# A change to a kernel

A Trainium2 kernel in raw Bass. Each change is traced through the code before it is run; then its result is given, and at the end why.

## The inputs

The reference program's inputs, by name, type and shape:

~~~text
x: float32 [16, 256, 256]
cond_1024: float32 [16, 256]
L0_cond_conv_b: float32 [256]
L0_cond_Wp: float32 [256, 128]
L0_cond_bp: float32 [128]
L0_cond_Ws: float32 [256, 64]
L0_cond_bs: float32 [64]
L0_cond_A_log: float32 [64]
L0_cond_dt_log: float32 [64]
L0_cond_Wo: float32 [64, 256]
L0_cond_bo: float32 [256]
L1_cond_Wx: float32 [256, 256]
L1_cond_Wh: float32 [256, 256]
L1_cond_b: float32 [256]
~~~

## The kernel

This version passes the check below.

~~~python
import concourse.bass as bass
from concourse import mybir
from contextlib import ExitStack
FP32 = mybir.dt.float32
BF16 = mybir.dt.bfloat16
ACT = mybir.ActivationFunctionType
ALU = mybir.AluOpType
SQUARE_SCALE = 0.5188665390014648
LOG1P = [(-0.042396362870931625, 0.8761447668075562), (-0.7386612892150879, 0.7267640233039856),
         (-1.2038626670837402, 0.11630015820264816), (0.5237411260604858, 0.29748833179473877)]
class Chunk:
    def __init__(self, lap, at):
        self.lap, self.at = lap, at
    def __add__(self, d):
        return Chunk(self.lap, self.at + d)
    def count(self, per_chunk, plus):
        v = per_chunk * self.at + plus
        return v if isinstance(self.lap, int) else self.lap * (4 * per_chunk) + v
    def laps(self, per_lap, plus=0):
        v = per_lap * (self.at // 4 + 1 + plus)
        return v if isinstance(self.lap, int) else self.lap * per_lap + v
    @property
    def slot(self):
        return self.at % 4
    @property
    def pair(self):
        return self.at % 2
def build(nc, x, cond, conv_b, Wp, bp, Ws, bs, A_log, dt_log, Wo, bo, Wx, Wh, b, out):
    B, L, D = x.shape
    N = Ws.shape[1]
    TAPS = B
    P = 128
    HALVES = D // P
    STEPS = 16
    COLS = STEPS * B
    CHUNKS = L // STEPS
    RING = 4
    HALO = (TAPS - 1) * B
    TILE_T = P // B
    TILES = COLS // P
    BH = B // 2
    POOL_TAPS = 8
    PE_TAPS = {1: (6, 4), 2: (3, 3)}
    FIRST_POOL_TAPS = {1: (4, 4), 2: (5, 5)}
    PRODUCT_BUFFERS = 4
    FIRST_LOOPED, LAPS = 1, 3
    assert CHUNKS == FIRST_LOOPED + RING * LAPS + 3 and 2 * N == P and TILES == 2 and HALVES == 2
    ctx = ExitStack()
    with ctx:
        def sb(name, shape, dt=FP32):
            return ctx.enter_context(nc.sbuf_tensor(name, shape, dt))
        def sem(name):
            return ctx.enter_context(nc.semaphore(name))
        most_diagonals = max(max(n) for n in PE_TAPS.values())
        Wp_sb = sb("Wp_sb", [P, HALVES, 2 * N])
        Ws_sb = sb("Ws_sb", [P, HALVES, N])
        Wx_sb = sb("Wx_sb", [P, HALVES, D])
        Wh_sb = sb("Wh_sb", [P, HALVES, D])
        diagonals = sb("diagonals", [P, HALVES, most_diagonals, P])
        Wo_bo = sb("Wo_bo", [N + 1, D])
        Wo_boT = sb("Wo_boT", [P, HALVES, N + 1])
        Wox = sb("Wox", [N + 1, D])
        b_row = sb("b_row", [N + 1, D])
        cond_rows = sb("cond_rows", [B + 1, D])
        bp_row = sb("bp_row", [1, 2 * N])
        n_rows = sb("n_rows", [3, N])
        columns = sb("columns", [P, HALVES * (TAPS + 1) + 4])
        taps = columns[:, 0:HALVES * (TAPS + 1)].rearrange("p (h k) -> p h k", h=HALVES)
        conv_bT = taps[:, :, TAPS]
        after = HALVES * (TAPS + 1)
        bp_col = columns[:, after:after + 1]
        bs_col = columns[:, after + 1:after + 2]
        logs = columns[:, after + 2:after + 4]
        warm = sb("warm", [P, len(LOG1P)])
        logs_abs = sb("logs_abs", [P, 2])
        logs_exp = sb("logs_exp", [P, 2])
        logs_squares = sb("logs_squares", [P, len(LOG1P), 2])
        logs_sp = sb("logs_sp", [P, 2])
        dt_A = sb("dt_A", [P, 1])
        decay = sb("decay", [P, 1])
        decays = sb("decays", [P, BH, STEPS])
        ident = sb("ident", [P, P])
        x_rows = sb("x_rows", [P, RING, TILES, D])
        x_again = sb("x_again", [P, RING, TILES, D])
        xT = sb("xT", [P, HALVES, HALO + RING * COLS])
        products = sb("products", [P, PRODUCT_BUFFERS, COLS])
        pool_conv = sb("pool_conv", [P, 2, HALVES, COLS])
        conv = sb("conv", [P, 2, HALVES, COLS])
        z_abs = sb("z_abs", [P, BH, STEPS])
        z_exp = sb("z_exp", [P, BH, STEPS])
        z_squares = sb("z_squares", [P, len(LOG1P), BH, STEPS])
        z_relu = sb("z_relu", [P, BH, STEPS])
        shifts = sb("shifts", [P, len(LOG1P)])
        u_sb = sb("u_sb", [P, BH, STEPS])
        c_tanh = sb("c_tanh", [P, BH, STEPS])
        drive = sb("drive", [P, BH, STEPS])
        state = sb("state", [P, 2, BH, STEPS])
        yT = sb("yT", [N + 1, RING, COLS])
        hT = sb("hT", [P, RING, HALVES, COLS])
        out_rows = sb("out_rows", [P, RING, D])
        BANK = 512
        psum = ctx.enter_context(nc.psum_tensor("psum", [P, 8 * BANK], FP32))
        rec_ps = [psum[:, 2 * q * BANK:2 * (q + 1) * BANK].rearrange("p (m n) -> p m n", m=HALVES)
                  for q in range(2)]
        xt_ps, proj_ps, *out_ps = [psum[:, q * BANK:(q + 1) * BANK] for q in range(4, 8)]
        w_in = {n: sem("in_" + n) for n in ("Wp", "Ws", "Wx", "Wh", "Wo", "bo", "b", "cond", "conv_b", "vectors")}
        rows_in = [sem(f"rows_in{r}") for r in range(RING)]
        again_in = [sem(f"again_in{r}") for r in range(RING)]
        cleared = sem("cleared")
        ident_ready = sem("ident_ready")
        taps_ps_ready = sem("taps_ps_ready")
        vectors_ps_ready = sem("vectors_ps_ready")
        vectors_ready = sem("vectors_ready")
        shifts_ready = sem("shifts_ready")
        diagonals_ready = sem("diagonals_ready")
        diagonal_sums = sem("diagonal_sums")
        taps_ready = sem("taps_ready")
        WoT_ps_ready = sem("WoT_ps_ready")
        WoT_ready = sem("WoT_ready")
        Wox_ps_ready = sem("Wox_ps_ready")
        Wox_copied = sem("Wox_copied")
        Wox_ready = sem("Wox_ready")
        consts = sem("consts")
        logs_act = sem("logs_act")
        xt_ps_ready = sem("xt_ps_ready")
        xt_ready = sem("xt_ready")
        halo_ready = sem("halo_ready")
        pool_step = sem("pool_step")
        product_ready = sem("product_ready")
        pool_base = [sem(f"pool_base{h}") for h in range(HALVES)]
        conv_step = [sem(f"conv_step{h}") for h in range(HALVES)]
        conv_ready = [sem(f"conv_ready{h}") for h in range(HALVES)]
        proj_ready = sem("proj_ready")
        abs_ready = sem("abs_ready")
        exp_ready = sem("exp_ready")
        squares_ready = sem("squares_ready")
        relu_ready = sem("relu_ready")
        u_ready = sem("u_ready")
        tanh_ready = sem("tanh_ready")
        tail_step = sem("tail_step")
        y_ready = sem("y_ready")
        mm_ready = sem("mm_ready")
        h_ready = sem("h_ready")
        out_ps_ready = sem("out_ps_ready")
        out_ready = sem("out_ready")
        stored = [sem(f"stored{r}") for r in range(RING)]
        block = ctx.enter_context(nc.Block())
        CLEARED = 4
        FIRST_AT = dict(project=3, transposes=0, evacuate=2, absolutes=5, exponential=6, squares={7: (0, 1), 8: (2, 3)},
                        relus=9, inputs=10, tanhs=11,
                        tail={7: (0,), 8: (1,), 9: (2,), 10: (3, 4), 11: (5, 6), 12: (7, 8), 13: (9,)})
        USUAL_AT = dict(project=0, transposes=4, evacuate=6, absolutes=2, exponential=3,
                        squares={4: (0,), 5: (1,), 6: (2,), 7: (3,)}, relus=8, inputs=9, tanhs=10,
                        tail={5: (0,), 6: (1,), 7: (2,), 8: (3,), 9: (4,), 10: (5,), 11: (6, 7), 12: (8, 9)})
        CARRIED = 7
        CHAIN = len(LOG1P) + 4
        def windows(eng, window):
            for w in range(FIRST_LOOPED):
                window(Chunk(0, w), w)
            with eng.Fori(0, LAPS) as lap:
                for w in range(RING):
                    window(Chunk(lap, FIRST_LOOPED + w), None)
            for w in range(CHUNKS - 3, CHUNKS):
                window(Chunk(0, w), w)
        PRODUCTS = HALVES * POOL_TAPS
        SUMS = HALVES * (POOL_TAPS - 1)
        FIRST_SUMS = sum(FIRST_POOL_TAPS[1]) + sum(FIRST_POOL_TAPS[2])
        def is_early(c):
            return isinstance(c.lap, int) and c.at in PE_TAPS
        def sums_before(c, h, k):
            if is_early(c):
                first = sum(FIRST_POOL_TAPS[1]) * (c.at - 1) + sum(FIRST_POOL_TAPS[c.at][:h]) + k - PE_TAPS[c.at][h]
                return lambda plus: first + plus
            return lambda plus: (c + -3).count(SUMS, FIRST_SUMS + h * (POOL_TAPS - 1) + k - 1 + plus)
        def product_slot(c, h, k):
            return sums_before(Chunk(0, c.at), h, k)(0) % PRODUCT_BUFFERS
        def dve_first(c, h):
            return PE_TAPS[c.at][h] + FIRST_POOL_TAPS[c.at][h] if is_early(c) else POOL_TAPS
        def dve_taps_before(c, h, k):
            steps = [TAPS - 1] + [TAPS - dve_first(Chunk(0, n), h) - 1 for n in PE_TAPS]
            if is_early(c):
                return sum(steps[:c.at]) + k - dve_first(c, h)
            return (c + -3).count(TAPS - POOL_TAPS - 1, sum(steps) + k - POOL_TAPS)
        def stores_before(c):
            v = 16 * (c.at // 2 + 1)
            return v if isinstance(c.lap, int) else c.lap * (16 * RING // 2) + v
        def exists(w, ahead):
            return w is None or 0 <= w + ahead < CHUNKS
        def rows_of(t, c, j):
            first = c.count(STEPS, TILE_T * j)
            return t[:, bass.ds(first, TILE_T), :].rearrange("b t d -> t b d")
        @block.sync
        def _(sp):
            def load(dst, c, done):
                for j in range(TILES):
                    sp.dma_start(dst[:, c.slot, j, :], rows_of(x, c, j)).then_inc(done[c.slot], 16)
            sp.dma_start(cond_rows[0:B, :], cond).then_inc(w_in["cond"], 16)
            load(x_rows, Chunk(0, 0), rows_in)
            load(x_rows, Chunk(0, 1), rows_in)
            sp.dma_start(Wh_sb[:, :, :], Wh.rearrange("(k p) n -> p k n", p=P)).then_inc(w_in["Wh"], 16)
            sp.dma_start(Ws_sb[:, :, :], Ws.rearrange("(k p) n -> p k n", p=P)).then_inc(w_in["Ws"], 16)
            sp.dma_start(Wo_bo[0:N, :], Wo).then_inc(w_in["Wo"], 16)
            sp.dma_start(Wx_sb[:, :, :], Wx.rearrange("(k p) n -> p k n", p=P)).then_inc(w_in["Wx"], 16)
            load(x_rows, Chunk(0, 2), rows_in)
            sp.dma_start(Wp_sb[:, :, :], Wp.rearrange("(k p) n -> p k n", p=P)).then_inc(w_in["Wp"], 16)
            def load_chunk(c):
                sp.wait_ge(xt_ps_ready, c.count(1, -RING + 1))
                load(x_rows, c, rows_in)
                sp.wait_ge(out_ready, c.count(TILES, -(RING - 1) * TILES))
                load(x_again, c, again_in)
            for n in range(RING):
                if n == RING - 1:
                    load(x_rows, Chunk(0, n), rows_in)
                load(x_again, Chunk(0, n), again_in)
            with sp.Fori(0, CHUNKS // RING - 1) as lap:
                for n in range(RING):
                    load_chunk(Chunk(lap, RING + n))
            for k in range(RING):
                sp.wait_ge(stored[k], 16 * (CHUNKS // 2 + 1))
        @block.gpsimd
        def _(pool):
            pool.memset(ident[:, :], 0.0).then_inc(ident_ready, 1)
            for i, (shift, _) in enumerate(LOG1P):
                pool.memset(shifts[:, i:i + 1], shift).then_inc(shifts_ready, 1)
            pool.wait_ge(ident_ready, 1)
            pool.affine_select(out=ident[:, :], in_=ident[:, :], compare_op=ALU.not_equal, fill=1.0,
                               base=0, pattern=[[-1, P]], channel_multiplier=1).then_inc(ident_ready, 1)
            pool.dma_start(bp_row[:, :], bp.rearrange("(o n) -> o n", o=1)).then_inc(w_in["vectors"], 16)
            for row, v in enumerate((bs, A_log, dt_log)):
                pool.dma_start(n_rows[row:row + 1, :], v.rearrange("(o n) -> o n", o=1)).then_inc(w_in["vectors"], 16)
            pool.dma_start(Wo_bo[N:N + 1, :], bo.rearrange("(o n) -> o n", o=1)).then_inc(w_in["bo"], 16)
            def add_taps(c, h, k, first=1):
                p = sums_before(c, h, k)
                pool.wait_ge(product_ready, p(1))
                if k > first:
                    pool.wait_ge(pool_step, p(0))
                else:
                    pool.wait_ge(pool_base[h], c.count(1, 0))
                acc = pool_conv[:, c.pair, h, :]
                ins = pool.tensor_tensor(acc, acc, products[:, product_slot(c, h, k), :], ALU.add)
                ins.then_inc(pool_step, 1)
            pool.wait_ge(taps_ready, 1)
            pool.wait_ge(ident_ready, 2)
            for h in range(HALVES):
                n = max(PE_TAPS[c][h] for c in PE_TAPS)
                pool.tensor_tensor(diagonals[:, h, 0:n, :], ident[:, :].unsqueeze(1).broadcast_to([P, n, P]),
                                   taps[:, h, 0:n].unsqueeze(2).broadcast_to([P, n, P]),
                                   ALU.mult).then_inc(diagonals_ready, 1)
            pool.dma_start(b_row[N:N + 1, :], b.rearrange("(o n) -> o n", o=1)).then_inc(w_in["b"], 16)
            for n in PE_TAPS:
                for h in range(HALVES):
                    for k in range(FIRST_POOL_TAPS[n][h]):
                        add_taps(Chunk(0, n), h, PE_TAPS[n][h] + k, PE_TAPS[n][h])
            def window(c, w):
                if exists(w, 3):
                    for h in range(HALVES):
                        for k in range(1, POOL_TAPS):
                            add_taps(c + 3, h, k)
            windows(pool, window)
        packed = [(0, slice(0, N)), (1, slice(N, P))]
        def unpacked(ap, half):
            return ap.rearrange("p (t b) -> p b t", b=B)[:, half * BH:(half + 1) * BH, :]
        @block.scalar
        def _(act):
            act.dma_start(cond_rows[B:B + 1, :], conv_b.rearrange("(o n) -> o n", o=1)).then_inc(w_in["conv_b"], 16)
            act.wait_ge(shifts_ready, len(LOG1P))
            nc.scalar.activation(warm[:, :], shifts[:, :], ACT.Exp)
            act.wait_ge(taps_ps_ready, 1)
            nc.scalar.activation(columns[:, 0:after], out_ps[0][:, 0:after], ACT.Copy).then_inc(taps_ready, 1)
            def store(c, j):
                k = 2 * c.pair + j
                act.wait_ge(out_ready, c.count(TILES, j + 1))
                act.dma_start(rows_of(out, c, j), out_rows[:, k, :]).then_inc(stored[k], 16)
            def evacuate(c, h):
                if h == 0:
                    act.wait_ge(xt_ps_ready, c.count(1, 1))
                first = HALO + COLS * c.slot
                nc.scalar.activation(xT[:, h, first:first + COLS], xt_ps[:, h * COLS:(h + 1) * COLS],
                                     ACT.Copy).then_inc(xt_ready, 1)
            def history(c, h):
                act.wait_ge(xt_ready, c.count(HALVES, h + 1))
                end = HALO + COLS * RING
                nc.scalar.activation(xT[:, h, 0:HALO], xT[:, h, end - HALO:end], ACT.Copy).then_inc(halo_ready, 1)
            def from_diagonals(n, h):
                act.wait_ge(diagonal_sums, (n - 1) * HALVES + h + 1)
                nc.scalar.activation(pool_conv[:, n % 2, h, :], rec_ps[1][:, h, (n - 1) * COLS:n * COLS], ACT.Identity,
                                     bias=conv_bT[:, h:h + 1]).then_inc(pool_base[h], 1)
            def multiply(c, h, k):
                at = HALO + COLS * c.slot + (k - TAPS + 1) * B
                src = xT[:, h, at:at + COLS]
                weight = taps[:, h, k:k + 1]
                if k == 0:
                    act.wait_ge(xt_ready, c.count(HALVES, h + 1))
                    if c.slot == 0 and c.at >= RING:
                        act.wait_ge(halo_ready, c.laps(HALVES, -1))
                    act.wait_ge(conv_ready[h], c.count(1, -1))
                    nc.scalar.activation(pool_conv[:, c.pair, h, :], src, ACT.Identity, scale=weight,
                                         bias=conv_bT[:, h:h + 1]).then_inc(pool_base[h], 1)
                    return
                if is_early(c) and k == PE_TAPS[c.at][h]:
                    act.wait_ge(xt_ready, c.count(HALVES, h + 1))
                if not (c.at == 1 and is_early(c) and sums_before(c, h, k)(0) < PRODUCT_BUFFERS):
                    act.wait_ge(pool_step, sums_before(c, h, k)(1 - PRODUCT_BUFFERS))
                nc.scalar.activation(products[:, product_slot(c, h, k), :], src, ACT.Copy,
                                     scale=weight).then_inc(product_ready, 1)
            FIRST_PRODUCTS = [(n, h, PE_TAPS[n][h] + k) for n in PE_TAPS for h in range(HALVES)
                              for k in range(FIRST_POOL_TAPS[n][h])]
            FIRST_PRODUCTS += [(3, i // POOL_TAPS, i % POOL_TAPS) for i in range(PRODUCTS - CARRIED)]
            def multiply_first(first, end):
                for n, h, k in FIRST_PRODUCTS[first:end]:
                    multiply(Chunk(0, n), h, k)
            def absolutes(c):
                act.wait_ge(proj_ready, c.count(1, 1))
                if c.at >= 1:
                    act.wait_ge(y_ready, c.count(2, 0))
                for half, rows in packed:
                    nc.scalar.activation(z_abs[rows, :, :], unpacked(proj_ps[0:N, 0:COLS], half), ACT.Abs,
                                         bias=bp_col[0:N, :]).then_inc(abs_ready, 1)
            def exponential(c):
                act.wait_ge(abs_ready, c.count(2, 2))
                nc.scalar.activation(z_exp[:, :, :], z_abs[:, :, :], ACT.Exp, scale=-1.0).then_inc(exp_ready, 1)
            def squares(c, factors):
                if 0 in factors:
                    act.wait_ge(exp_ready, c.count(1, 1))
                for i in factors:
                    nc.scalar.activation(z_squares[:, i, :, :], z_exp[:, :, :], ACT.Square, scale=SQUARE_SCALE,
                                         bias=shifts[:, i:i + 1]).then_inc(squares_ready, 1)
            def relus(c):
                for half, rows in packed:
                    nc.scalar.activation(z_relu[rows, :, :], unpacked(proj_ps[0:N, 0:COLS], half), ACT.Relu,
                                         bias=bp_col[0:N, :]).then_inc(relu_ready, 1)
            def inputs(c):
                for half, rows in packed:
                    nc.scalar.activation(u_sb[rows, :, :], unpacked(proj_ps[0:N, COLS:2 * COLS], half),
                                         ACT.Identity, bias=bs_col[0:N, :]).then_inc(u_ready, 1)
            def tanhs(c):
                for half, rows in packed:
                    last = nc.scalar.activation(c_tanh[rows, :, :], unpacked(proj_ps[N:P, 0:COLS], half),
                                                ACT.Tanh, bias=bp_col[N:P, :])
                    last.then_inc(tanh_ready, 1)
            evacuate(Chunk(0, 0), 0)
            evacuate(Chunk(0, 0), 1)
            act.wait_ge(taps_ready, 1)
            nc.scalar.activation(hT[:, RING - 1, :, COLS - B:COLS], taps[:, :, 0:TAPS], ACT.Copy).then_inc(h_ready, 1)
            evacuate(Chunk(0, 1), 0)
            evacuate(Chunk(0, 1), 1)
            act.wait_ge(vectors_ps_ready, 1)
            nc.scalar.activation(columns[:, after:], out_ps[1][:, 0:4], ACT.Copy).then_inc(vectors_ready, 1)
            act.wait_ge(vectors_ready, 1)
            nc.scalar.activation(logs_abs[:, :], logs, ACT.Abs).then_inc(logs_act, 1)
            act.wait_ge(logs_act, 1)
            nc.scalar.activation(logs_exp[:, :], logs_abs[:, :], ACT.Exp, scale=-1.0).then_inc(logs_act, 1)
            act.wait_ge(logs_act, 2)
            for i in range(len(LOG1P)):
                nc.scalar.activation(logs_squares[:, i, :], logs_exp[:, :], ACT.Square, scale=SQUARE_SCALE,
                                     bias=shifts[:, i:i + 1]).then_inc(logs_act, 1)
            multiply_first(0, 4)
            from_diagonals(1, 0)
            inputs(Chunk(0, 0))
            act.wait_ge(WoT_ps_ready, 1)
            nc.scalar.activation(Wo_boT[:, :, :], out_ps[1][:, 4:4 + HALVES * (N + 1)].rearrange("p (k n) -> p k n", k=HALVES),
                                 ACT.Copy).then_inc(WoT_ready, 1)
            multiply_first(4, 6)
            from_diagonals(1, 1)
            absolutes(Chunk(0, 0))
            exponential(Chunk(0, 0))
            squares(Chunk(0, 0), (0, 1, 2, 3))
            relus(Chunk(0, 0))
            multiply_first(6, 7)
            evacuate(Chunk(0, 2), 0)
            evacuate(Chunk(0, 2), 1)
            tanhs(Chunk(0, 0))
            multiply_first(7, 8)
            act.wait_ge(Wox_ps_ready, 1)
            nc.scalar.activation(Wox[:, :], out_ps[0][0:N + 1, 0:D], ACT.Copy).then_inc(Wox_copied, 1)
            multiply_first(8, 10)
            from_diagonals(2, 0)
            multiply_first(10, 11)
            from_diagonals(2, 1)
            multiply_first(11, 12)
            FIRST_PRODUCTS_AT = [2, 2, 1, 1, 1, 1, 1, 1, 1, 1, 1, 1, 1, 0, 0, 0]
            BEFORE = 12
            assert BEFORE + sum(FIRST_PRODUCTS_AT) == len(FIRST_PRODUCTS)
            def window(c, w):
                for s in range(STEPS):
                    act.wait_ge(mm_ready, c.count(STEPS, s + 1))
                    cols = slice(s * B, (s + 1) * B)
                    nc.scalar.activation(hT[:, c.slot, :, cols], rec_ps[c.pair][:, :, cols], ACT.Tanh).then_inc(h_ready, 1)
                    at = FIRST_AT if w == 0 else USUAL_AT
                    if exists(w, 1):
                        n = c + 1
                        if s == at["absolutes"]:
                            absolutes(n)
                        if s == at["exponential"]:
                            exponential(n)
                        squares(n, at["squares"].get(s, ()))
                        if s == at["relus"]:
                            relus(n)
                        if s == at["inputs"]:
                            inputs(n)
                        if s == at["tanhs"]:
                            tanhs(n)
                    if w == 0:
                        multiply_first(BEFORE + sum(FIRST_PRODUCTS_AT[:s]), BEFORE + sum(FIRST_PRODUCTS_AT[:s + 1]))
                    elif exists(w, 2) and s < CARRIED - 1:
                        for i in range(PRODUCTS - CARRIED + (s + 1 if s else 0), PRODUCTS - CARRIED + s + 2):
                            multiply(c + 2, i // POOL_TAPS, i % POOL_TAPS)
                    if exists(w, 3):
                        if s - at["evacuate"] in (0, 1):
                            evacuate(c + 3, s - at["evacuate"])
                        if w != 0 and s >= CARRIED:
                            multiply(c + 3, (s - CARRIED) // POOL_TAPS, (s - CARRIED) % POOL_TAPS)
                        if (c + 3).slot == RING - 1 and s in (14, 15):
                            history(c + 3, s - 14)
                    if exists(w, -1) and s == 11:
                        store(c + -1, 1)
                    if exists(w, -1) and s == 1:
                        store(c + -1, 0)
            windows(act, window)
            store(Chunk(0, CHUNKS - 1), 0)
            store(Chunk(0, CHUNKS - 1), 1)
        @block.tensor
        def _(pe):
            def transposes(c, j):
                if j == 0:
                    pe.wait_ge(rows_in[c.slot], c.laps(16 * TILES))
                    if c.at >= 1:
                        pe.wait_ge(xt_ready, c.count(HALVES, 0))
                for h in range(HALVES):
                    last = nc.tensor.transpose(xt_ps[:, h * COLS + j * P:h * COLS + (j + 1) * P],
                                               x_rows[:, c.slot, j, h * P:(h + 1) * P], ident[:, :])
                if j == TILES - 1:
                    last.then_inc(xt_ps_ready, 1)
            def xT_of(c, h):
                first = HALO + COLS * c.slot
                return xT[:, h, first:first + COLS]
            def diagonal_taps(n, h):
                pe.wait_ge(diagonals_ready, h + 1)
                pe.wait_ge(xt_ready, n * HALVES + h + 1)
                if n > 1:
                    pe.wait_ge(pool_base[h], n - 1)
                for k in range(PE_TAPS[n][h]):
                    at = HALO + n * COLS + (k - TAPS + 1) * B
                    last = nc.tensor.matmul(rec_ps[1][:, h, (n - 1) * COLS:n * COLS], diagonals[:, h, k, :],
                                            xT[:, h, at:at + COLS], start=k == 0, stop=k == PE_TAPS[n][h] - 1)
                last.then_inc(diagonal_sums, 1)
            def inputs(c, k):
                if k == 0 and c.at >= 1:
                    pe.wait_ge(tanh_ready, c.count(2, 0))
                pe.wait_ge(xt_ready, c.count(HALVES, k + 1))
                nc.tensor.matmul(proj_ps[0:N, COLS:2 * COLS], Ws_sb[:, k, :], xT_of(c, k),
                                 start=k == 0, stop=k == HALVES - 1)
            def project(c, k):
                if k == 0 and c.at == 0 and isinstance(c.lap, int):
                    pe.wait_ge(u_ready, 2)
                pe.wait_ge(conv_ready[k], c.count(1, 1))
                last = nc.tensor.matmul(proj_ps[:, 0:COLS], Wp_sb[:, k, :], conv[:, c.pair, k, :],
                                        start=k == 0, stop=k == HALVES - 1)
                if k == HALVES - 1:
                    last.then_inc(proj_ready, 1)
            ALL, MAIN, REST = slice(0, 256), slice(0, 216), slice(216, 256)
            def drive_x(c, m, k, cols=ALL, start=None):
                if c.at == 1 and isinstance(c.lap, int) and k == 0:
                    pe.wait_ge(pool_base[m], 2)
                nc.tensor.matmul(rec_ps[c.pair][:, m, cols], Wx_sb[:, k, m * P:(m + 1) * P], xT_of(c, k)[:, cols],
                                 start=k == 0 if start is None else start, stop=False, skip_group_check=True)
            def drive_y(c, m):
                if m == 0:
                    pe.wait_ge(y_ready, c.count(2, 2))
                nc.tensor.matmul(rec_ps[c.pair][:, m, 0:COLS], Wox[:, m * P:(m + 1) * P], yT[:, c.slot, :],
                                 start=False, stop=False, skip_group_check=True)
            def out_y(c, j, cols=ALL):
                nc.tensor.matmul(out_ps[j][:, cols], yT[:, c.slot, j * P:(j + 1) * P], Wo_bo[:, cols],
                                 start=cols != REST, stop=False, skip_group_check=True)
            def out_h(c, j):
                pe.wait_ge(h_ready, c.count(STEPS, (j + 1) * TILE_T + 1))
                for m in range(HALVES):
                    last = nc.tensor.matmul(out_ps[j][:, m * P:(m + 1) * P],
                                            hT[:, c.slot, m, j * P:(j + 1) * P], ident[:, :],
                                            is_transpose=True,
                                            start=False, stop=True, skip_group_check=True)
                last.then_inc(out_ps_ready, 1)
            def copies(c, m, s, n):
                bank = (2 * c.pair + m) * BANK
                apart = BANK // 2 - s * B
                return psum[:, bank + s * B:bank + s * B + n * apart].rearrange(
                    "p (d n) -> p d n", n=apart)[:, :, 0:B]
            def step(c, s):
                before = c if s else c + -1
                col = (s - 1) % STEPS * B
                h = [hT[:, before.slot, k, col:col + B] for k in range(HALVES)]
                pe.wait_ge(h_ready, c.count(STEPS, s + 1))
                n = 3 if s else 2
                for m in range(HALVES):
                    for k in range(HALVES):
                        last = nc.tensor.matmul(copies(c, m, s, n), Wh_sb[:, k, m * P:(m + 1) * P],
                                                h[k].unsqueeze(1).broadcast_to([P, n, B]),
                                                start=False, stop=k == 1, skip_group_check=True)
                last.then_inc(mm_ready, 1)
            pe.wait_ge(ident_ready, 2)
            pe.wait_ge(w_in["cond"], 16)
            pe.wait_ge(w_in["conv_b"], 16)
            for h in range(HALVES):
                last = nc.tensor.transpose(out_ps[0][:, h * (TAPS + 1):(h + 1) * (TAPS + 1)],
                                           cond_rows[:, h * P:(h + 1) * P], ident[0:B + 1, 0:B + 1])
            last.then_inc(taps_ps_ready, 1)
            transposes(Chunk(0, 0), 0)
            transposes(Chunk(0, 0), 1)
            transposes(Chunk(0, 1), 0)
            transposes(Chunk(0, 1), 1)
            pe.wait_ge(w_in["vectors"], 16 * 4)
            nc.tensor.transpose(out_ps[1][:, 0:1], bp_row[:, :], ident[0:1, 0:1])
            for rows in range(2):
                last = nc.tensor.matmul(out_ps[1][rows * N:(rows + 1) * N, 1:4], n_rows[:, :],
                                        ident[0:3, 0:3], start=True, stop=True)
            last.then_inc(vectors_ps_ready, 1)
            pe.wait_ge(w_in["Ws"], 16)
            for k in range(HALVES):
                inputs(Chunk(0, 0), k)
            pe.wait_ge(w_in["Wo"], 16)
            pe.wait_ge(w_in["bo"], 16)
            pe.wait_ge(vectors_ready, 1)
            for h in range(HALVES):
                last = nc.tensor.transpose(out_ps[1][:, 4 + h * (N + 1):4 + (h + 1) * (N + 1)], Wo_bo[:, h * P:(h + 1) * P],
                                           ident[0:N + 1, 0:N + 1])
            last.then_inc(WoT_ps_ready, 1)
            diagonal_taps(1, 0)
            diagonal_taps(1, 1)
            pe.wait_ge(w_in["Wp"], 16)
            for k in range(HALVES):
                project(Chunk(0, 0), k)
            transposes(Chunk(0, 2), 0)
            transposes(Chunk(0, 2), 1)
            pe.wait_ge(w_in["Wx"], 16)
            pe.wait_ge(WoT_ready, 1)
            pe.wait_ge(taps_ready, 1)
            for k in range(HALVES):
                last = nc.tensor.matmul(out_ps[0][0:N + 1, 0:D], Wo_boT[:, k, :], Wx_sb[:, k, :],
                                        start=k == 0, stop=k == HALVES - 1)
            last.then_inc(Wox_ps_ready, 1)
            for m in range(HALVES):
                for k in range(HALVES):
                    drive_x(Chunk(0, 0), m, k)
            diagonal_taps(2, 0)
            diagonal_taps(2, 1)
            pe.wait_ge(Wox_ready, 1)
            pe.wait_ge(cleared, CLEARED)
            for m in range(HALVES):
                drive_y(Chunk(0, 0), m)
            pe.wait_ge(w_in["Wh"], 16)
            DRIVE_X_AT = (6, 7, 8, 9)
            def window(c, w):
                for s in range(STEPS):
                    step(c, s)
                    at = FIRST_AT if w == 0 else USUAL_AT
                    if exists(w, 3) and s - at["transposes"] in (0, 1):
                        transposes(c + 3, s - at["transposes"])
                    if w == 0:
                        if s in (1, 2):
                            inputs(c + 1, s - 1)
                        elif s - at["project"] in (0, 1):
                            project(c + 1, s - at["project"])
                        elif s in DRIVE_X_AT:
                            i = DRIVE_X_AT.index(s)
                            drive_x(c + 1, i // 2, i % 2)
                        elif s in (12, 13):
                            inputs(c + 2, s - 12)
                        elif s >= 14:
                            drive_y(c + 1, s - 14)
                    elif exists(w, 1):
                        n = c + 1
                        if s - at["project"] in (0, 1):
                            project(n, s - at["project"])
                        elif 6 <= s < 10:
                            if s < 8:
                                drive_x(n, 0, s - 6, MAIN, start=False)
                            else:
                                drive_x(n, 1, s - 8)
                        elif s >= 14:
                            drive_y(n, s - 14)
                        if s in (4, 5):
                            drive_x(n, 0, s - 4, REST, start=s == 4)
                        if exists(w, 2) and s in (12, 13):
                            inputs(c + 2, s - 12)
                    if exists(w, -1):
                        if s == 2:
                            out_y(c + -1, 1, MAIN)
                        if s == 3:
                            out_y(c + -1, 1, REST)
                            out_h(c + -1, 1)
                    if s == 10:
                        out_y(c, 0, MAIN)
                    if s == 11:
                        out_y(c, 0, REST)
                        out_h(c, 0)
            windows(pe, window)
            out_y(Chunk(0, CHUNKS - 1), 1)
            out_h(Chunk(0, CHUNKS - 1), 1)
        @block.vector
        def _(dve):
            for k in range(RING):
                dve.sem_inc(stored[k], 16)
            nc.vector.memset(yT[N:N + 1, :, :], 1.0).then_inc(cleared, 1)
            nc.vector.memset(decays[:, :, 1:], 1.0).then_inc(cleared, 1)
            nc.vector.memset(decays[:, :, 0], 0.0).then_inc(cleared, 1)
            nc.vector.memset(state[:, 1, :, :], 0.0).then_inc(cleared, 1)
            def first_taps(h, k):
                start = (TAPS - 1 - k) * B
                acc = conv[:, 0, h, start:COLS]
                src = xT[:, h, HALO:HALO + COLS - start]
                weight = taps[:, h, k:k + 1]
                if k == TAPS - 1:
                    dve.wait_ge(xt_ready, h + 1)
                    ins = nc.vector.tensor_scalar(acc, src, weight, conv_bT[:, h:h + 1], ALU.mult, ALU.add)
                else:
                    dve.wait_ge(conv_step[h], TAPS - 1 - k)
                    ins = nc.vector.scalar_tensor_tensor(out=acc, in0=src, scalar=weight, in1=acc,
                                                         op0=ALU.mult, op1=ALU.add)
                ins.then_inc(conv_step[h] if k else conv_ready[h], 1)
            def taps_of(c, h, k):
                acc = conv[:, c.pair, h, :]
                at = HALO + COLS * c.slot + (k - TAPS + 1) * B
                src = xT[:, h, at:at + COLS]
                weight = taps[:, h, k:k + 1]
                if k == dve_first(c, h):
                    if c.slot == 0 and c.at >= RING:
                        dve.wait_ge(halo_ready, c.laps(HALVES, -1))
                    dve.wait_ge(pool_step, sums_before(c, h, k - 1)(1))
                    so_far = pool_conv[:, c.pair, h, :]
                else:
                    dve.wait_ge(conv_step[h], dve_taps_before(c, h, k))
                    so_far = acc
                ins = nc.vector.scalar_tensor_tensor(out=acc, in0=src, scalar=weight, in1=so_far,
                                                     op0=ALU.mult, op1=ALU.add)
                ins.then_inc(conv_ready[h] if k == TAPS - 1 else conv_step[h], 1)
            def tail(c, i):
                n = len(LOG1P)
                s_now, s_old = state[:, c.pair, :, :], state[:, 1 - c.pair, :, :]
                if 0 < i <= CHAIN:
                    dve.wait_ge(tail_step, c.count(CHAIN, i))
                if i < n:
                    dve.wait_ge(squares_ready, c.count(n, i + 1))
                    so_far = drive if i else z_exp
                    nc.vector.scalar_tensor_tensor(out=drive[:, :, :], in0=z_squares[:, i, :, :], scalar=LOG1P[i][1],
                                                   in1=so_far[:, :, :], op0=ALU.add, op1=ALU.mult).then_inc(tail_step, 1)
                elif i == n:
                    dve.wait_ge(relu_ready, c.count(2, 2))
                    nc.vector.tensor_tensor(drive[:, :, :], drive[:, :, :], z_relu[:, :, :], ALU.add).then_inc(tail_step, 1)
                elif i == n + 1:
                    dve.wait_ge(u_ready, c.count(2, 2))
                    nc.vector.tensor_tensor(drive[:, :, :], drive[:, :, :], u_sb[:, :, :], ALU.mult).then_inc(tail_step, 1)
                elif i == n + 2:
                    nc.vector.scalar_tensor_tensor(out=drive[:, :, 0], in0=s_old[:, :, STEPS - 1], scalar=decay[:, :],
                                                   in1=drive[:, :, 0], op0=ALU.mult, op1=ALU.add).then_inc(tail_step, 1)
                elif i == n + 3:
                    nc.vector.tensor_tensor_scan(s_now.rearrange("p b t -> p (b t)"),
                                                 decays[:, :, :].rearrange("p b t -> p (b t)"),
                                                 drive[:, :, :].rearrange("p b t -> p (b t)"),
                                                 0.0, ALU.mult, ALU.add).then_inc(tail_step, 1)
                else:
                    half = i - CHAIN
                    rows = packed[half][1]
                    if half == 0:
                        dve.wait_ge(tanh_ready, c.count(2, 2))
                    nc.vector.scalar_tensor_tensor(out=unpacked(yT[0:N, c.slot, :], half), in0=c_tanh[rows, :, :],
                                                   scalar=logs_sp[rows, 1:2], in1=s_now[rows, :, :],
                                                   op0=ALU.mult, op1=ALU.mult).then_inc(y_ready, 1)
            TAIL = CHAIN + 2
            def add_x(c, j):
                k = 2 * c.pair + j
                dve.wait_ge(out_ps_ready, c.count(TILES, j + 1))
                if j == 0:
                    dve.wait_ge(again_in[c.slot], c.laps(16 * TILES))
                dve.wait_ge(stored[k], stores_before(c))
                nc.vector.tensor_tensor(out_rows[:, k, :], out_ps[j][:, 0:D], x_again[:, c.slot, j, :],
                                        ALU.add).then_inc(out_ready, 1)
            dve.wait_ge(taps_ready, 1)
            dve.wait_ge(cleared, CLEARED)
            n_factors = len(LOG1P)
            def set_up(i):
                if i:
                    dve.wait_ge(consts, i)
                if i < n_factors:
                    dve.wait_ge(logs_act, i + 3)
                    so_far = logs_sp if i else logs_exp
                    ins = nc.vector.scalar_tensor_tensor(out=logs_sp[:, :], in0=logs_squares[:, i, :], scalar=LOG1P[i][1],
                                                         in1=so_far[:, :], op0=ALU.add, op1=ALU.mult)
                elif i == n_factors:
                    ins = nc.vector.scalar_tensor_tensor(out=logs_sp[:, :], in0=logs, scalar=0.0, in1=logs_sp[:, :],
                                                         op0=ALU.max, op1=ALU.add)
                elif i == n_factors + 1:
                    ins = nc.vector.tensor_tensor(dt_A[:, :], logs_sp[:, 0:1], logs_sp[:, 1:2], ALU.mult)
                elif i == n_factors + 2:
                    ins = nc.vector.tensor_scalar(decay[:, :], dt_A[:, :], -1.0, 1.0, ALU.mult, ALU.add)
                elif i == n_factors + 3:
                    ins = nc.vector.tensor_scalar(decays[:, :, :], decays[:, :, :], decay[:, :], None, ALU.mult)
                ins.then_inc(consts, 1)
            SET_UP = n_factors + 4
            for k in reversed(range(TAPS)):
                for h in range(HALVES):
                    first_taps(h, k)
            dve.wait_ge(vectors_ready, 1)
            for i in range(SET_UP):
                set_up(i)
            dve.wait_ge(consts, SET_UP)
            one_0, one_1, two_0, two_1 = [[(n, h, k) for k in range(dve_first(Chunk(0, n), h), TAPS)]
                                          for n in PE_TAPS for h in range(HALVES)]
            FIRST_TAPS = one_0 + one_1 + two_0[:3]
            for i in range(5):
                FIRST_TAPS += [two_0[3 + i], two_1[i]]
            FIRST_TAPS += two_1[5:]
            IN_TAIL = 4
            FIRST_TAPS_AT = [9, 2, 2, 2, 1, 1, 2, 2, 1, 1, 1, 1, 1, 0, 1, 2, 1]
            assert sum(FIRST_TAPS_AT) == len(FIRST_TAPS)
            for i in range(TAIL):
                tail(Chunk(0, 0), i)
                if 1 <= i <= IN_TAIL:
                    taps_of(Chunk(0, 1), *FIRST_TAPS[i - 1][1:])
            dve.wait_ge(Wox_copied, 1)
            dve.wait_ge(w_in["b"], 16)
            nc.vector.tensor_tensor(Wox[N:N + 1, :], Wox[N:N + 1, :], b_row[N:N + 1, :], ALU.add).then_inc(Wox_ready, 1)
            for n, h, k in FIRST_TAPS[IN_TAIL:FIRST_TAPS_AT[0]]:
                taps_of(Chunk(0, n), h, k)
            TAPS_AT = [(1, 0)] * 7 + [(0, 1)] * 5 + [(0, 0), (0, 1), (1, 1), (0, 1)]
            assert [sum(n[h] for n in TAPS_AT) for h in range(HALVES)] == [TAPS - POOL_TAPS] * HALVES
            def window(c, w):
                tap = [POOL_TAPS] * HALVES
                for s in range(STEPS):
                    steps_of_tail = (FIRST_AT if w == 0 else USUAL_AT)["tail"].get(s, ()) if exists(w, 1) else ()
                    for i in steps_of_tail[:1]:
                        tail(c + 1, i)
                    if w == 0:
                        for n, h, k in FIRST_TAPS[sum(FIRST_TAPS_AT[:s + 1]):sum(FIRST_TAPS_AT[:s + 2])]:
                            taps_of(Chunk(0, n), h, k)
                    elif exists(w, 2):
                        for h in range(HALVES):
                            for _ in range(TAPS_AT[s][h]):
                                taps_of(c + 2, h, tap[h])
                                tap[h] += 1
                    for i in steps_of_tail[1:]:
                        tail(c + 1, i)
                    if exists(w, -1) and s == 4:
                        add_x(c + -1, 1)
                    if s == (15 if w == 0 else 13):
                        add_x(c, 0)
            windows(dve, window)
            add_x(Chunk(0, CHUNKS - 1), 1)
def kernel(x, cond_1024, L0_cond_conv_b, L0_cond_Wp, L0_cond_bp, L0_cond_Ws, L0_cond_bs, L0_cond_A_log,
           L0_cond_dt_log, L0_cond_Wo, L0_cond_bo, L1_cond_Wx, L1_cond_Wh, L1_cond_b):
    import numpy as np
    import concourse.bacc as bacc
    from concourse.bass_utils import run_bass_kernel_spmd
    given = dict(x=x, cond=cond_1024, conv_b=L0_cond_conv_b, Wp=L0_cond_Wp, bp=L0_cond_bp, Ws=L0_cond_Ws,
                 bs=L0_cond_bs, A_log=L0_cond_A_log, dt_log=L0_cond_dt_log, Wo=L0_cond_Wo, bo=L0_cond_bo,
                 Wx=L1_cond_Wx, Wh=L1_cond_Wh, b=L1_cond_b)
    nc = bacc.Bacc("TRN2", target_bir_lowering=False, num_devices=1)
    arrays, args = {}, {}
    for name, a in given.items():
        a = np.ascontiguousarray(a)
        arrays[f"in_{name}"] = a
        args[name] = nc.dram_tensor(f"in_{name}", a.shape, mybir.dt.from_np(a.dtype), kind="ExternalInput").ap()
    args["out"] = nc.dram_tensor("out_dram", x.shape, FP32, kind="ExternalOutput").ap()
    build(nc, **args)
    r = run_bass_kernel_spmd(nc, [arrays], core_ids=[0])
    return r.results[0]["out_dram"]
~~~

## The check

Each version is built for the chip and then run in the instruction-level simulator with its race detector on. The run must end, and the outputs must be finite and agree with the reference within bounds. A version can fail by a data race, a semaphore race, a deadlock, NaN or inf, wrong values, a read of memory that it has not written, or a refusal by the build. The simulator fills memory that was never written with NaN and refuses most reads of bytes that still belong to an earlier tile. The race detector takes semaphore waits and drains, with what follows from them, as order. Queue order serves between TensorE's matmuls and transposes, except in the row-tile case below; on another engine it does not order a compute instruction's write after an earlier compute instruction's read, whatever the distance. It also counts as data races, when nothing orders them, two engines on one PSUM bank and 32-partition quadrant, reads included; two matmuls from different row tiles of one tiling mode into one bank and quadrant; and two Pool instructions in which different Q7 cores both read or both write the same 16 partitions, the cores being counted from each operand's start partition. A wait on an engine's compute instruction covers its earlier compute instructions. Most reads of SBUF or PSUM bytes last written under another tensor's name are refused, padding included.

## Change 1, to the kernel above

~~~diff
--- before.py
+++ after.py
@@ -341,7 +341,7 @@
             evacuate(Chunk(0, 0), 0)
             evacuate(Chunk(0, 0), 1)
             act.wait_ge(taps_ready, 1)
-            nc.scalar.activation(hT[:, RING - 1, :, COLS - B:COLS], taps[:, :, 0:TAPS], ACT.Copy).then_inc(h_ready, 1)
+            nc.scalar.activation(hT[:, RING - 1, :, COLS - B:COLS], taps[:, :, 0:TAPS], ACT.Copy).then_inc(h_ready, HALVES)
             evacuate(Chunk(0, 1), 0)
             evacuate(Chunk(0, 1), 1)
             act.wait_ge(vectors_ps_ready, 1)
@@ -383,9 +383,10 @@
             assert BEFORE + sum(FIRST_PRODUCTS_AT) == len(FIRST_PRODUCTS)
             def window(c, w):
                 for s in range(STEPS):
-                    act.wait_ge(mm_ready, c.count(STEPS, s + 1))
                     cols = slice(s * B, (s + 1) * B)
-                    nc.scalar.activation(hT[:, c.slot, :, cols], rec_ps[c.pair][:, :, cols], ACT.Tanh).then_inc(h_ready, 1)
+                    for m in range(HALVES):
+                        act.wait_ge(mm_ready, c.count(HALVES * STEPS, HALVES * s + m + 1))
+                        nc.scalar.activation(hT[:, c.slot, m, cols], rec_ps[c.pair][:, m, cols], ACT.Tanh).then_inc(h_ready, 1)
                     at = FIRST_AT if w == 0 else USUAL_AT
                     if exists(w, 1):
                         n = c + 1
@@ -473,7 +474,7 @@
                 nc.tensor.matmul(out_ps[j][:, cols], yT[:, c.slot, j * P:(j + 1) * P], Wo_bo[:, cols],
                                  start=cols != REST, stop=False, skip_group_check=True)
             def out_h(c, j):
-                pe.wait_ge(h_ready, c.count(STEPS, (j + 1) * TILE_T + 1))
+                pe.wait_ge(h_ready, c.count(HALVES * STEPS, HALVES * ((j + 1) * TILE_T + 1)))
                 for m in range(HALVES):
                     last = nc.tensor.matmul(out_ps[j][:, m * P:(m + 1) * P],
                                             hT[:, c.slot, m, j * P:(j + 1) * P], ident[:, :],
@@ -489,14 +490,16 @@
                 before = c if s else c + -1
                 col = (s - 1) % STEPS * B
                 h = [hT[:, before.slot, k, col:col + B] for k in range(HALVES)]
-                pe.wait_ge(h_ready, c.count(STEPS, s + 1))
                 n = 3 if s else 2
                 for m in range(HALVES):
                     for k in range(HALVES):
+                        if m == 0:
+                            pe.wait_ge(h_ready, c.count(HALVES * STEPS, HALVES * s + k + 1))
                         last = nc.tensor.matmul(copies(c, m, s, n), Wh_sb[:, k, m * P:(m + 1) * P],
                                                 h[k].unsqueeze(1).broadcast_to([P, n, B]),
                                                 start=False, stop=k == 1, skip_group_check=True)
-                last.then_inc(mm_ready, 1)
+                        if k == 1:
+                            last.then_inc(mm_ready, 1)
             pe.wait_ge(ident_ready, 2)
             pe.wait_ge(w_in["cond"], 16)
             pe.wait_ge(w_in["conv_b"], 16)
~~~

### Trace

1. The hunks in order.
 - Hunk 1: the seed activation into `hT[:, RING - 1, :, COLS - B:COLS]` raises `h_ready` by `HALVES` (2) instead of 1.
 - Hunk 2: the ACT window's single tanh over both halves becomes two, for m = 0 and 1, each with its own `mm_ready` wait and its own `h_ready` increment; they read `rec_ps[c.pair][:, m, cols]` and write `hT[:, c.slot, m, cols]`.
 - Hunk 3: the `h_ready` threshold in `out_h` is rescaled.
 - Hunk 4: in `step`, the one wait before all four matmuls becomes a wait before k=0 and one before k=1 of m=0; `mm_ready` rises after k=1 of each m.
 - No buffer, bank assignment, pool or tensor name changes.

2. Shapes. `TILES == 2` with COLS = 16·B and P = 128 gives COLS = 256, B = 16 and TILE_T = 8. `2 * N == P` gives N = 64. CHUNKS = 1 + 4·3 + 3 = 16. The PSUM tensor has 512-column banks: `rec_ps[0]` is banks 0 and 1, `rec_ps[1]` banks 2 and 3, and half m lies in bank 2·pair + m.

3. Do the `h_ready` counts agree? Let g = 16·chunk + s. The seed gives 2. Tanh g, half m, brings the count to 2 + 2g + m + 1. Step g needs tanh g−1, half k: 2 + 2(g−1) + k + 1 = 2g + k + 1.
 The code waits for `c.count(HALVES * STEPS, HALVES * s + k + 1)` = 32·chunk + 2s + k + 1, the same number.
 First trip, g=0: waits 1 and 2, both met by the seed, one increment of 2. Chunk 0, s=1: waits 3 and 4, from tanh 0. Looped chunk with lap=1, at=2 (chunk 6), s=5: lap·128 + 64 + 11 = 203 = 2·101 + 1. Last, chunk 15, s=15: 511 and 512; the final tanh ends at 514. The lap factor `4 * per_chunk` is 128, which is four chunks of 32. Exact throughout.

4. Do the `mm_ready` counts agree? Step g raises it at 2g+1 after (m=0, k=1) and at 2g+2 after (m=1, k=1). ACT waits for 32·chunk + 2s + m + 1. For g=0 that is 1 and 2, for g=255 it is 511 and 512. The `if k == 1` line stands inside the k loop after the matmul, so `last` is that half's final accumulation. No other line uses `mm_ready`.

5. `out_h` waits for 32·chunk + 2((j+1)·8 + 1). For chunk 0, j=0 that is 18: seed 2 plus eight tanhs of two halves, that is columns 0–127 in both halves. For j=1 it is 34, all sixteen. In the program the wait for j=0 of chunk c stands after step s=11, which had already waited for 2·11+2 = 24. Nothing can hang there.

6. Can the two engines wait on each other for ever? PE step g, m=0, k=1 needs tanh g−1, half 1, which needs step g−1, m=1. That lies earlier in the PE queue, and it needs no later PE instruction. Tanh g, half 0 needs step g, m=0 only. The dependencies always point backwards, so the handshake advances. The interleaved ACT work keeps its position after both halves of tanh s.

7. PSUM banks: can ACT read a bank while PE writes it? Take pair 0.
 After step g's first increment ACT reads bank 0 while PE writes m=1, bank 1: different banks.
 After ACT finishes half 0, PE may begin step g+1, m=0, k=0, which writes bank 0, while ACT reads bank 1 for half 1. Its wait for 2(g+1)+1 is reached only when the half-0 read of bank 0 is complete.
 Before PE reaches m=1 of step g+1 it has passed the k=1 wait, 2(g+1)+2, reached when ACT's read of bank 1 is complete. No wait stands at m=1, but the k=1 wait of m=0 precedes it in the same queue.

8. Do the extra copies escape the bank? `copies` writes at s·16, at 256 and at 512 − s·16, sixteen columns each. At s=1 the third covers 496–511; at s=15, 272–287. At s=0 n is 2, columns 0 and 256. The intermediate slice is wider than the bank, but `[:, :, 0:B]` trims it. m=0 never touches bank 1, so the overlap in step 7 is real separation.

9. PE work between steps: `drive_x` and `drive_y` write `rec_ps` of the next chunk's pair. For chunk c−1's last tanh (s=15), which reads that pair, the closing wait is step(c,0), k=1: both halves finished before the first `drive_x` at s=4. The return to c+1, s=0 writes the pair that `drive_y` filled, earlier in PE order. The early `from_diagonals` reads of banks 2 and 3 are ordered by `pool_base[m]` ≥ 2 in `drive_x`, untouched.

10. Did the removed whole-step waits order other things? PE formerly had all ACT work through tanh s−1 before any matmul of step s. Now (m=0, k=0) lacks half 1, but it reads only `h[0]` and writes only bank m=0. Every PE instruction after the step follows the k=1 wait, so it has the old cover. On ACT, only the half-0 tanh runs before step s is fully done; it writes `hT[:, slot, 0, cols]`, whose former readers, `step` and `out_h` four chunks back, precede in PE order the matmul waited on. `evacuate`, `history`, `absolutes` and `store` all follow the m=1 wait.

11. Accumulation and data. The order of matmuls is unchanged: m=0 k=0, k=1, then m=1. `start=False` stays, so no `has_written` bits are cleared. Half 0 at the first increment holds drive plus both k products, a complete sum; reading it then is a synchronised read. The page on PSUM in the Trainium skill requires the increment on the producing matmul itself, which is where it stands.

12. Legality. The new tanh operands are `[128, 16]` fp32, PSUM in and SBUF out, legal for ScalarE. Is an increment of 2 on an engine instruction allowed? The Trainium skill's overview lists compute semaphores as incremented by 1, which leaves a doubt about `then_inc(h_ready, HALVES)`. The printed code shows no builder check on it; a residual build risk remains. Each semaphore is raised by one engine alone, ACT for `h_ready` and PE for `mm_ready`, so no wait can be met by competing increments.

13. Weighing: counts, banks and covers all come out. The riskiest new access is PE's step g+1, m=0 write beside ACT's half-1 read of step g; the banks differ, and the wait `HALVES * s + k + 1` at k=1 closes the same bank before m=1. The remaining doubt is the increment of 2. The forecast is that the version passes.

Verdict before the run: it passes the check (chance of passing: 90 in 100).

### Result

The version passed the check. It also gave the right result on a Trainium2 chip.

## Why change 1 passed

A near version failed with a data race:

~~~text
PsumBankConflict: PSUM bank conflict (core 0): PE WRITE(psum) and the earlier Activation READ(psum) both use PSUM bank 1, partitions 0-31, and nothing orders them: the earlier instruction is Activation instruction #50 and engine PE is only synchronized with Activation instructions through #49.
Prior Instruction I-678 : ACT Activation wait:S[mm_ready]>=2 out=[dt.float32@hT_set+256:[[2048, 128], [1, 16]]] in=[dt.float32@psum_set+512:[[4096, 128], [1, 16]], 0, 1, 0] func=ActivationFunctionType.Tanh  update:S[h_ready]++1
[cut]
~~~

From that version to this one:

~~~diff
--- before.py
+++ after.py
@@ -492,7 +492,8 @@
                 h = [hT[:, before.slot, k, col:col + B] for k in range(HALVES)]
                 n = 3 if s else 2
-                for k in range(HALVES):
-                    pe.wait_ge(h_ready, c.count(HALVES * STEPS, HALVES * s + k + 1))
-                    for m in range(HALVES):
+                for m in range(HALVES):
+                    for k in range(HALVES):
+                        if m == 0:
+                            pe.wait_ge(h_ready, c.count(HALVES * STEPS, HALVES * s + k + 1))
                         last = nc.tensor.matmul(copies(c, m, s, n), Wh_sb[:, k, m * P:(m + 1) * P],
                                                 h[k].unsqueeze(1).broadcast_to([P, n, B]),
~~~

The place most easily broken is PSUM bank 2·pair + 1. After the split, ACT reads half 1 of a step on its own, while PE may already have begun the next step on half 0.

In this version `for m in range(HALVES):` is the outer loop. Both waits `pe.wait_ge(h_ready, c.count(HALVES * STEPS, HALVES * s + k + 1))` fall in m = 0, whose matmuls write only the half-0 bank. The k = 1 wait means that the previous step's half-1 tanh has finished, and it precedes every m = 1 matmul in PE's queue.

The near version had k outside. After the k = 0 wait alone it issued m = 0 and then m = 1, so it wrote the half-1 bank before the k = 1 wait. Its message shows this: the ACT read waits for `mm_ready` >= 2, is a Tanh from psum offset 512 (bank 1) and writes `hT_set+256`, that is half 1 of step 0. PE was synchronized through Activation #49 only, and the read is #50. The PE write is likely the next step's k = 0, m = 1 matmul; the cut message does not name it.

The deciding rule, two engines on one bank and quadrant with nothing ordering them, comes from the message, and the Trainium skill's PSUM page states it too.

The trace in hindsight. The forecast was right. Step 7 decided it: the k = 1 wait stands before any m = 1 matmul. The near version's message confirms that bank 1 is the exposed place.

Step 9's "first `drive_x` at s=4" holds in every window that has a chunk c−1 and a chunk c+1; the last window issues no `drive_x`. In `w == 0` the first `drive_x` stands at s = 6, since `DRIVE_X_AT = (6, 7, 8, 9)`, but there no tanh of an earlier chunk has to be covered.

Step 8 is too general in "The intermediate slice is wider than the bank". Its width is `n * apart`, that is 512 columns at s = 0 and 3·(256 − 16·s) after that, so it is wider than the 512-column bank only for s = 1 to 5. The columns that step 8 gives for the copies are right.

The counts recompute: 203 for chunk 6, s = 5, k = 0; 511 and 512 at the last step; 514 at the end; 18 and 34 in `out_h`.

The result settles step 12's doubt: the increment of 2 was accepted, and the chip's result was right.

To carry over. When one cross-engine wait is split by halves, check for each PSUM bank that the wait covering the other engine's last read of it precedes the first write to it, since swapping the loops over output half and contraction half can move that write ahead of the wait.
